# A change to a kernel

A Trainium2 kernel in raw Bass. Each change is traced through the code before it is run; then its result is given, and at the end why.

## The inputs

From the reference program:

~~~python
kernel_name = 'mk_adj_resnorm_d2_adj_r2_ad8b26'
_drawn_inputs = setup_inputs
def setup_inputs(seed: int=0):
    np.random.seed(seed)
    _w = jnp.asarray
    def _rec_inputs():
        import jax
        import jax.numpy as jnp
        _gk = jax.random.key(seed)
        x = -9.806e-05 + 1 * jax.random.normal(jax.random.fold_in(_gk, 1), (4096, 64), jnp.float32)
        _a = jax.random.bernoulli(jax.random.fold_in(_gk, 2), 0.000976562, (4096, 4096))
        _a = jnp.logical_or(_a, jnp.swapaxes(_a, -1, -2))
        _a = jnp.logical_or(_a, jnp.eye(4096, dtype=bool))
        adj = _a.astype(jnp.int32)
        return (x, adj)
    x, adj = _rec_inputs()
    def _L0_gnn_setup():
        import jax, jax.numpy as jnp
        import numpy as np
        ALPHA = 0.2
        NEG_BIG = -9000000000000000.0
        key = jax.random.key(seed)
        k1, k2, k3, k4, k5 = jax.random.split(key, 5)
        N, M, F_in, F_out = (4096, 4096, 64, 64)
        item_embs = jax.random.normal(k1, (N, F_in), dtype=jnp.float32)
        entity_embs = jax.random.normal(k2, (M, F_in), dtype=jnp.float32)
        adj = jax.random.randint(k3, (N, M), 0, 2, dtype=jnp.int32)
        W = jax.random.normal(k4, (F_in, F_out), dtype=jnp.float32)
        a = jax.random.normal(k5, (2 * F_out, 1), dtype=jnp.float32)
        return {'item_embs': item_embs, 'entity_embs': entity_embs, 'adj': adj, 'W': W, 'a': a}
    _L0_gnn_all = _L0_gnn_setup()
    _L0_gnn_in = {k: v for k, v in _L0_gnn_all.items() if k in ('entity_embs', 'W', 'a')}
    del _L0_gnn_all
    def _L1_gnn_setup():
        import jax, jax.numpy as jnp
        import numpy as np
        N = 6144
        IN_C = 64
        OUT_C = 64
        NEG_INF = -1000000000.0
        key = jax.random.key(seed)
        k1, k2, k3, k4 = jax.random.split(key, 4)
        x = jax.random.normal(k1, (N, IN_C), dtype=jnp.float32)
        edge_index = jax.random.randint(k2, (N, N), 0, 2, dtype=jnp.int32)
        weight_w = jax.random.normal(k3, (IN_C, OUT_C), dtype=jnp.float32) * (1.0 / np.sqrt(IN_C))
        weight_a = jax.random.normal(k4, (2 * OUT_C, 1), dtype=jnp.float32) * (1.0 / np.sqrt(OUT_C))
        bias = jnp.zeros((OUT_C,), dtype=jnp.float32)
        return {'x': x, 'edge_index': edge_index, 'weight_w': weight_w, 'weight_a': weight_a, 'bias': bias}
    _L1_gnn_all = _L1_gnn_setup()
    _L1_gnn_in = {k: v for k, v in _L1_gnn_all.items() if k in ('weight_w', 'weight_a', 'bias')}
    del _L1_gnn_all
    return {'x': x, 'adj': adj, 'L0_gnn_entity_embs': _L0_gnn_in['entity_embs'], 'L0_gnn_W': _L0_gnn_in['W'], 'L0_gnn_a': _L0_gnn_in['a'], 'L1_gnn_weight_w': _L1_gnn_in['weight_w'], 'L1_gnn_weight_a': _L1_gnn_in['weight_a'], 'L1_gnn_bias': _L1_gnn_in['bias']}
def setup_inputs(seed=0):
    import zlib
    import numpy as np
    out = dict(_drawn_inputs(seed))
    spreads = {'L1_gnn_bias': (0.0, 0.1)}
    factors = {}
    for name, (base, spread) in spreads.items():
        noise = np.random.default_rng([zlib.crc32(name.encode()), seed]).standard_normal(out[name].shape)
        drawn = base * np.exp(spread * noise) if base else spread * noise
        out[name] = jnp.asarray(drawn.astype(out[name].dtype))
    for name, factor in factors.items():
        out[name] = (out[name] * factor).astype(out[name].dtype)
    return out
~~~

## The kernel

This version passes the check below. Parts that the changes do not touch are left out, as marked.

~~~python
from contextlib import ExitStack
import concourse.bass as bass
from concourse import mybir
F32 = mybir.dt.float32
BF16 = mybir.dt.bfloat16
FP8 = mybir.dt.float8e4
I8 = mybir.dt.int8
I32 = mybir.dt.int32
ALU = mybir.AluOpType
ACT = mybir.ActivationFunctionType
AX = mybir.AxisListType
P = 128
ALPHAS = (0.2, 0.01)
LN_EPS = 1e-5
# ... lines 15 to 21 stand in the diff
    G = 32
    JT = N // P
    chunks = [(l, sum(w[:c]), w[c]) for l, w in enumerate(WIDTHS) for c in range(len(w))]
    NCH = len(chunks)
    NC = len(WIDTHS[0])
    assert all(sum(w) == JT for w in WIDTHS)
    RT = max(max(w) for w in WIDTHS)
    CW = RT * P
    HALF = N // 2
    Q = 4
    QW = N // 2
# ... lines 33 to 47 stand in the diff
    AB = 3
    BANK = 512
    FIRSTS = (0, NC)
    LAST = NCH - 1
    KNOWN = JT - WIDTHS[0][-1]
    PART = WIDTHS[1][0]
    assert 2 * PART <= RT and PART // 2 * P <= 512 and max(w[0] for w in WIDTHS[1:]) == PART
    SPREAD = (NC - 2, NC - 1)
    u_scr = nc.dram_tensor("u_row_scratch", [N], BF16, kind="Internal").ap()
    s_scr = nc.dram_tensor("S_rows_scratch", [2, N], F32, kind="Internal").ap()
    with ExitStack() as ctx:
        def sb(name, shape, dt=F32):
            return ctx.enter_context(nc.sbuf_tensor(name, shape, dt))
        def sem(name):
            return ctx.enter_context(nc.semaphore(name))
# ... lines 63 to 67 left out
        Pm = sb("Pm", [P, PB, CW])
        VE = sb("VE", [P, JT, F])
        X = sb("X", [P, JT, F1])
        junk = sb("junk", [P, 2, QW], I8)
        D = sb("D", [P, 2, RT, P], BF16)
        identf = sb("identf", [P, P])
        identb = sb("identb", [P, P], BF16)
        o = sb("o", [P, RT, F1])
        tAB = sb("tAB", [P, RT * (F1 + F)])
        tA = tAB[:, 0:RT * F1].rearrange("p (r f) -> p r f", f=F1)
        tB = tAB[:, RT * F1:].rearrange("p (r f) -> p r f", f=F)
# ... lines 79 to 86 stand in the diff
        ones = sb("ones", [P, G])
        onesb = sb("onesb", [P, P], BF16)
        totW = sb("totW", [P, F1])
# ... lines 90 to 105 left out
        rden, tot1, mean, tot2, var, rstd, mhalf = (
# ... lines 107 to 118 left out
        prod = Pm[:, 0:2, :].rearrange("p a b -> p (a b)").rearrange("p (n f) -> p n f", f=F)
        xprod = S_row[:, :, :].rearrange("p a b -> p (a b)").rearrange("p (n f) -> p n f", f=F)
        arep = tB[0:F, :, :].rearrange("p a b -> p (a b)").rearrange("p (k m) -> p k m", m=P)
# ... lines 122 to 132 stand in the diff
        scr_written, out_written = sem("scr_written"), sem("out_written")
# ... lines 134 to 140 stand in the diff
            sem(n) for n in ("udiag_done", "uspread_done", "u_saved"))
        uT_ready, uT_turned, uT_saved = (
            sem(n) for n in ("uT_ready", "uT_turned", "uT_saved"))
# ... lines 144 to 150 stand in the diff
        tanh_done, compared, max_done, D_ready = sem("tanh_done"), sem("compared"), sem("max_done"), sem("D_ready")
# ... lines 152 to 159 stand in the diff
        block = ctx.enter_context(nc.Block())
        def layer(C):
            return chunks[C][0]
        def at(what, C):
            table = IN_FIRST if C == NC else IN_LAYER_1 if layer(C) else IN_LAST if C == NC - 1 else AFTER_WIDE
            return table.get(what)
        def R(C):
            return chunks[C][2]
        def xcols(C):
            return slice(chunks[C][1], chunks[C][1] + chunks[C][2])
        def rows(C):
# ... lines 171 to 173 left out
        def segments(C):
            if C == NC:
                first_spread = rows(SPREAD[0]).start
                ends = [0, first_spread // 2, first_spread, KNOWN * P, N]
            elif C == NC + 1:
                ends = [0, QW, KNOWN * P, N]
# ... lines 180 to 193 stand in the diff
                        users += [("rows", C - 1)] + [("u", C - 1)] * (C - 1 in SPREAD)
                users += [("step", JT * C + J)]
        users += [("sums", LAST)]
        place = {user: n for n, user in enumerate(users)}
        def buf(what, number):
            return place[what, number] % ZB
        def wait_buf(eng, what, number):
# ... lines 201 to 207 stand in the diff
        for C in range(NCH):
            may = [k for k in range(JT * C, JT * (C + 1)) if place["step", k] >= ZB
                   and users[place["step", k] - ZB][0] == "step" and users[place["step", k] - ZB][1] >= JT * C]
            n = SEEDS[layer(C)][C - FIRSTS[layer(C)]]
# ... lines 212 to 219 left out
        def wait_v(eng, H):
            by_act = sum(h // 2 in ACT_TILES for h in range(H + 1))
            if H // 2 in ACT_TILES:
                eng.wait_ge(tanh_done, by_act)
            else:
                eng.wait_ge(compared, H + 1 - by_act)
        def wait_S(eng, C):
            if C < 2:
                eng.wait_ge(S_first_landed[C], 16)
            else:
                eng.wait_ge(S_landed[C % 2], 16 * (C // 2))
# ... lines 231 to 240 left out
        def halves_at(C, J):
            if C + 1 >= NC:
                return []
            first, end = max(AHEAD, 2 * chunks[C + 1][1]), 2 * (chunks[C + 1][1] + R(C + 1))
            return [h for h in range(first, end) if (h - first) * 27 // (end - first) == J]
# ... lines 246 to 264 stand in the diff
            return [(nxt, i // 2, i % 2) for i in range(n) if i * 29 // n + 1 == J]
        EXT_T, EXT_S = (0, slice(0, 2)), (1, slice(2, 3))
        def ext_places(event):
            n, cols = event
            w = cols.stop - cols.start
            return w, acc[0:w, 0, 0:P], acc[:, 0, 2 * P + 4 * n:2 * P + 4 * n + w]
        def chain(eng, sem_, count):
            def link(ins):
                count[0] += 1
                ins.then_inc(sem_, 1)
                eng.wait_ge(sem_, count[0])
# ... lines 276 to 335 left out
        def epilogue(eng, ns, link, C, sums=None, squares=None, inverse=None):
            n = R(C)
            b3 = [P, n, F]
            xs = X[:, xcols(C), 0:F]
            h, tAf, tBf = o[:, 0:n, 0:F], tA[:, 0:n, 0:F], tB[:, 0:n, :]
            def per_row(t):
                return t.unsqueeze(2).broadcast_to(b3)
            def per_feature(t):
                return t.unsqueeze(1).broadcast_to(b3)
            eng.wait_ge(totW_saved, layer(C) + 1)
            eng.wait_ge(proj_done, C + 1)
            eng.wait_ge(D_ready, flags_of(C))
            link(ns.tensor_tensor(tA[:, 0:n, :], flag[:, C % 2, 0:n].unsqueeze(2).broadcast_to([P, n, F1]),
                                  totW[:, :].unsqueeze(1).broadcast_to([P, n, F1]), ALU.mult))
            eng.wait_ge(o_saved, C + 1)
            if C == NC:
                eng.wait_ge(weights_done, 1)
# ... lines 353 to 355 left out
            ns.tensor_tensor(o[:, 0:n, :], o[:, 0:n, :], tA[:, 0:n, :], ALU.add).then_inc(flag_added, 1)
            if C == LAST:
                reciprocal(C)
            eng.wait_ge(rden_done, C + 1)
# ... lines 360 to 388 stand in the diff
        def reciprocal(C):
            nc.vector.wait_ge(flag_added, C + 1)
            nc.vector.reciprocal(rden[:, 0:R(C)], o[:, 0:R(C), F]).then_inc(rden_done, 1)
        @block.gpsimd
        def _(pool):
            link = chain(pool, pool_chain, [0])
            g = nc.gpsimd
            g.memset(identf[:, :], 0.0).then_inc(ident_done, 1)
            g.memset(W1p[:, :], 0.0).then_inc(memsets, 1)
            g.memset(totW[:, F:F1], float(N)).then_inc(memsets, 1)
            g.memset(ones[:, :], 1.0).then_inc(memsets, 1)
# ... lines 400 to 405 left out
            g.memset(mhalf[:, :], -0.5).then_inc(memsets, 1)
            g.memset(X[:, :, F:F1], 1.0).then_inc(memsets, 1)
            pool.wait_ge(ident_done, 1)
# ... lines 409 to 416 stand in the diff
            pool.wait_ge(S_first_written, 16)
            for C in range(2):
# ... lines 419 to 425 stand in the diff
            for half in range(2):
                g.tensor_copy(W1p[:, half * F1 + F:(half + 1) * F1], identf[:, (half + 1) * F - 1:(half + 1) * F])\
                    .then_inc(W1p_done, 1)
            pool.wait_ge(norm2_done, 1)
# ... lines 430 to 435 stand in the diff
                    epilogue(pool, g, link, C, inverse=inverse)
        @block.scalar
        def _(act):
            a = nc.scalar
            act.dma_start(wraw[:, 1, :], W1).then_inc(w_loaded, 16)
# ... lines 441 to 453 stand in the diff
                             bias=tanh_bias[:, :], scale=40.0, saturate=False).then_inc(tanh_done, 1)
            def save_rows(C):
# ... lines 456 to 462 left out
                a.activation(rowsS[0:R(C), :], zps[0:R(C), buf("rows", C), BANK:BANK + P], ACT.Copy)\
                    .then_inc(rows_saved, 1)
            def save_u(g, sl):
                act.wait_ge(uspread_done, g + 1)
                a.activation(u_row[:, sl], u_bank(g)[:, 0:sl.stop - sl.start], ACT.Copy).then_inc(u_saved, 1)
            def save_spread_u(C):
                act.wait_ge(uspread_done, JT // GT + C - SPREAD[0] + 1)
                act.wait_ge(max_done, 2 * JT)
                a.activation(u_row[:, rows(C)], zps[:, buf("u", C), 0:R(C) * P], ACT.Copy).then_inc(u_saved, 1)
            def weigh_parts():
# ... lines 473 to 481 stand in the diff
                    act.wait_ge(flag_added, NC)
                a.activation(totW[:, 0:F], zps[:, buf("totals W", l), 0:F], ACT.Copy)\
                    .then_inc(totW_saved, 1)
            def save_acc(C):
                act.wait_ge(pv_done, JT * (C + 1))
                if 1 <= C <= NC:
                    act.wait_ge(uS_ready, C + 1)
                if C > NC:
# ... lines 490 to 499 stand in the diff
                groups = R(C) // n * G
                a.activation(acc_dens[0:groups, 0:n * P], acc[0:groups, 1, 0:n * P], ACT.Copy)\
                    .then_inc(acc_saved, 1)
            def save_o(C):
                act.wait_ge(proj_done, C + 1)
                if C:
                    act.wait_ge(new_done, C)
# ... lines 507 to 509 left out
                if C == NC:
                    for s in range(2):
                        last = a.activation(o[:, :, :].rearrange("p (part r) f -> p part r f", part=2)
# ... lines 513 to 515 left out
                    last.then_inc(o_saved, 1)
                    return
                if layer(C):
                    for s in range(2):
                        last = a.activation(o[:, s * h:(s + 1) * h, :], z[:, 0:h * 2 * P]
                                            .rearrange("p (r c) -> p r c", c=2 * P)[:, :, s * F1:(s + 1) * F1], ACT.Copy)
                    last.then_inc(o_saved, 1)
                    return
                for s in range(2):
                    a.activation(o[:, s * h:(s + 1) * h, 0:F], z[:, 0:h * P]
                                 .rearrange("p (r s f) -> p s r f", s=2, f=F)[:, s], ACT.Copy)
                a.activation(o[:, 0:R(C), F].rearrange("p (q r) -> p r q", r=n),
# ... lines 528 to 535 stand in the diff
            for g in range(JT // GT):
                save_u(g, slice(g * GT * P, (g + 1) * GT * P))
            for H in range(SETUP_AT, AHEAD):
                convert(H)
            for C in range(NCH):
                act.wait_ge(ebias_done, 3 + 3 * (C >= NC) + 3 * (C > NC))
                wait_S(act, C)
                for J in range(JT):
                    k = JT * C + J
                    if C:
# ... lines 546 to 549 left out
                        if J == at("elu", C):
                            elu_exp(C - 1)
                        if layer(C - 1) == 0 and J == at("rows", C) + 1:
# ... lines 553 to 561 stand in the diff
                    if C == NC and J == KNOWN:
                        weigh_parts()
# ... lines 564 to 566 left out
                    for n in seeds_at.get(k, []):
                        wait_buf(act, "step", n)
                        a.activation(zps[:, buf("step", n), 0:R(C) * P], S_row[:, C % 2, 0:R(C) * P], ACT.Relu,
                                     bias=ntau_col[:, layer(C), n % JT:n % JT + 1]).then_inc(seed_done, 1)
# ... lines 571 to 574 left out
                    if k >= PB:
                        act.wait_ge(pv_done, k - PB + 1)
                    a.activation(Pm[:, k % PB, 0:R(C) * P], zps[:, buf("step", k), 0:R(C) * P], ACT.Exp,
                                 bias=ebias[:, layer(C), int(seeded(k)), J:J + 1])\
# ... lines 579 to 582 left out
        def _(dve):
# ... lines 584 to 586 left out
            dve.wait_ge(w_loaded, 96)
# ... lines 588 to 592 left out
            for q in range(4):
                last = d.tensor_copy(pick[:, q:q + 1], identf[:, q * G:q * G + 1])
            last.then_inc(pick_done, 1)
            dve.wait_ge(wT_turned, 1)
            d.tensor_copy(wT, zps[0:F, 0:2, 0:F]).then_inc(wT_saved, 1)
            dve.wait_ge(wbc_done, 1)
            d.tensor_copy(wbc[:, :, :], zps[:, 1, BANK:BANK + 4 * F].rearrange("p (k f) -> p k f", f=F))\
                .then_inc(wbc_saved, 1)
            dve.wait_ge(wbc_saved, 1)
# ... lines 602 to 607 stand in the diff
                    link(d.tensor_reduce(ext[:, 0:1], t_col[:, :], AX.X, ALU.max))
                    link(d.tensor_reduce(ext[:, 1:2], t_col[:, :], AX.X, ALU.min))
                if cols.stop == 3:
                    link(d.tensor_reduce(ext[:, 2:3], s_col[:, :], AX.X, ALU.min))
                negated = slice(max(cols.start, 1), cols.stop)
                d.tensor_scalar(ext[:, negated], ext[:, negated], -1.0, None, ALU.mult).then_inc(ext_done, 1)
            def ext_max(event):
                n, cols = event
# ... lines 616 to 620 left out
            def ext_in(event):
                n, cols = event
# ... lines 623 to 635 left out
            def t_columns(l, cols):
                al = ALPHAS[l]
                link(d.tensor_scalar(tau_col[:, l, cols], t_col[:, cols], 1.0 - al, None, ALU.mult))
                d.tensor_scalar(ntau_col[:, l, cols], t_col[:, cols], al - 1.0, None, ALU.mult).then_inc(ebias_done, 1)
# ... lines 640 to 646 left out
            def norms():
                link(d.tensor_tensor(wsq, wbc[:, 2:4, :], wbc[:, 2:4, :], ALU.mult))
                link(d.tensor_reduce(norm2[:, :], wsq, AX.X, ALU.add))
                d.tensor_scalar(norm2[:, :], norm2[:, :], 1.01 * F, 1.0, ALU.mult, ALU.add).then_inc(norm2_done, 1)
            def bounds():
                dve.wait_ge(bound_done, 1)
                g = bound[:, 1:2], bound[:, 1:2], bound[:, 0:1]
# ... lines 654 to 662 stand in the diff
                                ALU.is_gt, ALU.subtract, saturate=False).then_inc(compared, 1)
            maxima = [0]
            def row_max(C, r, q):
                at = maxima[0]
                maxima[0] += 1
                rt = chunks[C][1] + r
                cols = segments(C)[q]
# ... lines 670 to 673 left out
                if C in (NC, NC + 1):
                    for c in range(NC):
                        if cols.start < rows(c).stop and rows(c).start < cols.stop:
                            if c in SPREAD:
                                dve.wait_ge(u_saved, JT // GT + c - SPREAD[0] + 1)
# ... lines 679 to 686 left out
            def row_terms(C, qs):
                l, xc, n = layer(C), xcols(C), R(C)
# ... lines 689 to 697 left out
            def write_diagonals(C, first):
                for r in range(R(C)):
                    last = d.tensor_scalar(D[:, C % 2, first + r, :], identb[:, :], g8[:, r:r + 1], None, ALU.mult)
# ... lines 701 to 717 left out
            def second_diagonals():
# ... lines 719 to 724 left out
                for part in range(2):
                    last = d.tensor_tensor(part_weight[:, part * PART:(part + 1) * PART], g_least[:, :],
                                           g_parts[:, part, :], ALU.subtract)
                last.then_inc(parts_done, 1)
            def u_diagonals(C):
                n = R(C)
                dve.wait_ge(turned, JT * (C + 1))
                dve.wait_ge(uS_ready, C + 2)
                d.tensor_tensor(D[:, C % 2, 0:n, :], identb[:, :].unsqueeze(1).broadcast_to([P, n, P]),
# ... lines 734 to 745 stand in the diff
                link(d.tensor_reduce(t_col[:, xc], tB[:, 0:R(C), :], AX.X, ALU.add))
                dve.wait_ge(uS_turned, C + 1)
                d.tensor_scalar(uS[:, 0, 0:R(C)], t_col[:, xc], uoff[:, 1:2], None, ALU.add)
# ... lines 749 to 754 left out
            d.tensor_scalar(uS[:, 0, :], t_col[:, :], uoff[:, 0:1], None, ALU.add).then_inc(uT_ready, 1)
            dve.wait_ge(uT_turned, 1)
            d.tensor_copy(rowsU[:, :], acc[0:JT, 1, 3 * P:4 * P]).then_inc(uT_saved, 1)
# ... lines 758 to 766 left out
            for n in range(2 * R(0)):
                if n == 1:
                    dve.wait_ge(uS_turned, 1)
                    d.tensor_copy(rowsS[:, :], acc[0:JT, 1, 0:P]).then_inc(rows_saved, 1)
# ... lines 771 to 777 left out
            for C in range(NCH):
                wait_S(dve, C)
                nxt = C + 1
# ... lines 781 to 787 stand in the diff
                        if J == at("squares", C):
                            squares(C - 1)
                        if J == at("scores", C):
                            scores(C - 1)
                            if C - 1 in SPREAD:
                                cols = slice(0 if C == NC - 1 else KNOWN, xcols(C - 1).stop)
# ... lines 794 to 800 left out
                    if not seeded(k):
                        dve.wait_ge(turned, k + 1)
# ... lines 803 to 810 stand in the diff
                    if C == NC and J == at("second", C):
                        second_diagonals()
                    for piece in pieces_at(C, J):
# ... lines 814 to 818 left out
        def _(pe):
            t = nc.tensor
            pe.wait_ge(w_loaded, 96)
            pe.wait_ge(ident_done, 2)
            for l in range(2):
                last = t.transpose(zps[0:F, l, 0:F], wraw[:, l, :], identf[0:F, 0:F])
            last.then_inc(wT_turned, 1)
            pe.wait_ge(arep_done, 4)
            pe.wait_ge(wT_saved, 1)
            for k in range(4):
                last = t.matmul(zps[:, 1, BANK + k * F:BANK + (k + 1) * F], arep[:, k, :], wT[:, k // 2, :],
# ... lines 830 to 838 left out
            def spread_u_rows(g):
                if g >= 2 * ZB:
                    pe.wait_ge(u_saved, g - 2 * ZB + 1)
                for i in range(GT):
                    n = g * GT + i
                    last = t.matmul(u_bank(g)[:, i * P:(i + 1) * P], identb[0:JT, n:n + 1].broadcast_to([JT, P]),
                                    rowsU[:, :], start=True, stop=True)
                last.then_inc(uspread_done, 1)
            def spread_u(C):
                pe.wait_ge(udiag_done, C - SPREAD[0] + 1)
                wait_buf(pe, "u", C)
                for r in range(0, R(C), GT):
                    last = t.matmul(zps[:, buf("u", C), r * P:(r + GT) * P], onesb[:, :],
                                    D[:, C % 2, r:r + GT, :].rearrange("p n m -> p (n m)"), start=True, stop=True)
                last.then_inc(uspread_done, 1)
            def turn_ext(event):
                n, cols = event
                w, turned_ext, spread = ext_places(event)
                pe.wait_ge(ext_done, n + 1)
                t.transpose(turned_ext, ext[:, cols], identf[:, :]).then_inc(ext_turned, 1)
            def spread_ext(event):
                n, cols = event
                w, turned_ext, spread = ext_places(event)
# ... lines 862 to 877 stand in the diff
                z = buf("sums", C)
# ... lines 879 to 885 stand in the diff
                for r in range(R(C) // 2):
                    t.matmul(zps[:, z, r * P:(r + 1) * P], acc_sums[:, r * P:(r + 1) * P],
                             identf[:, :], start=True, stop=True)
                n, groups = group_tiles(C), R(C) // group_tiles(C)
                for r in range(n):
                    last = t.matmul(zps[:, z, BANK + r * 4:BANK + r * 4 + groups],
                                    acc_dens[0:groups * G, r * P:(r + 1) * P], pick[0:groups * G, 0:groups],
                                    start=True, stop=True)
                last.then_inc(proj_done, 1)
            def product(k):
                C, J = k // JT, k % JT
                if J == 0:
                    if C == 0:
                        pe.wait_ge(rows_saved, 1)
                    else:
                        pe.wait_ge(acc_saved, C)
                pe.wait_ge(exp_done, k + 1)
# ... lines 903 to 912 stand in the diff
                w = group_tiles(C) * P
                for q in range(R(C) * P // w):
                    last = t.matmul(acc[q * G:(q + 1) * G, 1, 0:w], ones[:, :],
                                    Pm[:, k % PB, q * w:(q + 1) * w], start=first, stop=end)
                last.then_inc(pv_done, 1)
# ... lines 918 to 921 left out
            t.transpose(acc[0:JT, 1, 3 * P:4 * P], uS[:, 0, 0:JT], identf[:, :]).then_inc(uT_turned, 1)
# ... lines 923 to 926 left out
            pe.wait_ge(uS_ready, 1)
            t.transpose(acc[0:JT, 1, 0:P], uS[:, 1, 0:JT], identf[:, :]).then_inc(uS_turned, 1)
# ... lines 929 to 943 stand in the diff
                            project(C - 1)
                        if J == at("rows", C):
# ... lines 946 to 948 left out
                    second = C == NC and J >= KNOWN
# ... lines 950 to 953 left out
                    else:
                        wait_buf(pe, "step", k)
                    for r in range(R(C)):
                        last = t.matmul(zps[:, buf("step", k), r * P:(r + 1) * P],
# ... lines 958 to 981 left out
~~~

## The check

Each version is built for the chip and then run in the instruction-level simulator with its race detector on. The run must end, and the outputs must be finite and agree with the reference within bounds. A version can fail by a data race, a semaphore race, a deadlock, NaN or inf, wrong values, a read of memory that it has not written, or a refusal by the build. The simulator fills memory that was never written with NaN and refuses most reads of bytes that still belong to an earlier tile.

## Change 1, to the kernel above

~~~diff
--- before.py
+++ after.py
@@ -15,7 +15,7 @@
 ONE_AS_INT8, HALF_AS_INT8 = 56.0, 48.0
 MASK_MARGIN = 60.0
 WIDTHS = ((4, 8, 8, 8, 4), (4, 8, 8, 8, 4))
-SEEDS = ((29, 28, 28, 16, 24), (26, 18, 18, 10, 0))
+SEEDS = ((29, 28, 28, 16, 26), (26, 18, 18, 10, 0))
 def build(nc, x, adj, E, W0, a0, W1, a1, bias, out):
     N, F = x.shape
     F1 = F + 1
@@ -33,15 +33,16 @@
     BY_ACT = (slice(0, 4), slice(4, 12, 2), slice(20, 28, 4))
     ACT_TILES = {rt for tiles in BY_ACT for rt in range(JT)[tiles]}
     AHEAD = 2 * (WIDTHS[0][0] + 1)
-    EARLY_J = 4
     SEED_AHEAD = 2
     LAG = 2
     SETUP_AT = 2
-    SAVE_ACC, PROJECT, SAVE_O, RECIPROCAL = 1, 3, 4, 7
-    AFTER_WIDE = dict(elu=11, sums=14, squares=18, scores=24, rows=26)
-    IN_LAST = dict(elu=10, sums=13, squares=17, scores=21, rows=22)
-    IN_FIRST = dict(elu=9, sums=11, squares=14, scores=17, rows=19, maxima=22, second=24, totals=21)
-    IN_LAYER_1 = dict(sums=14, squares=19)
+    SAVE_ACC, PROJECT, SAVE_O, TOTALS_W = 1, 3, 4, 5
+    AFTER_WIDE = dict(reciprocal=7, elu=10, sums=13, squares=17, scores=22, rows=25)
+    IN_LAST = dict(reciprocal=6, elu=9, sums=13, squares=17, scores=21, rows=23)
+    IN_FIRST = dict(reciprocal=6, elu=8, sums=10, squares=13, scores=15, rows=17, maxima=19, second=21)
+    IN_LAYER_1 = dict(reciprocal=7, sums=13, squares=18)
+    BEHIND_FIRST = 2
+    EARLY = (4, 5, 7, 8, 9, 10, 11, 12, 14, 15, 18, 19, 22, 24)
     GT = 4
     PB = 3
     ZB = 3
@@ -79,8 +80,6 @@
         acc_sums = tAB[:, 0:CW // 2]
         acc_dens = tAB[:, CW // 2:CW // 2 + 2 * P]
         wbc = sb("wbc", [P, 4, F])
-        bias_bc = sb("bias_bc", [P, F])
-        W1d = sb("W1d", [F, F])
         W1p = sb("W1p", [P, 2 * F1])
         W1_first = sb("W1_first", [P, F])
         pick = sb("pick", [P, 4])
@@ -122,11 +121,13 @@
         wraw = o[0:F, 0:2, 0:F]
         wT = tA[0:F, 0:2, 0:F]
         wsq = tB[:, 0:2, :]
-        colsum = tA[:, 7, 0:F]
-        totrep = tAB[0:F, 0:P]
+        ONES_AT = PART * P
+        SUMS = PART // 2 * P + 1
+        assert all(w[0] == PART and 2 * w[0] <= RT for w in WIDTHS)
+        totrep = tAB[F:2 * F, RT * (F1 + F) - 2 * P:]
         zps = ctx.enter_context(nc.psum_tensor("zps", [P, ZB, CW], F32))
         acc = ctx.enter_context(nc.psum_tensor("acc", [P, 2, BANK], F32))
-        w_loaded, b_loaded, e_loaded, x_loaded = sem("w_loaded"), sem("b_loaded"), sem("e_loaded"), sem("x_loaded")
+        w_loaded, e_loaded, x_loaded = sem("w_loaded"), sem("e_loaded"), sem("x_loaded")
         adj_landed = [sem(f"adj_landed{b}") for b in range(AB)]
         S_landed = [sem("S_landed0"), sem("S_landed1")]
         u_landed = [sem(f"u_landed{c}") for c in range(NC)]
@@ -134,7 +135,7 @@
         memsets, ident_done, bias_set = sem("memsets"), sem("ident_done"), sem("bias_set")
         arep_done, wT_turned, wT_saved = sem("arep_done"), sem("wT_turned"), sem("wT_saved")
         wbc_done, wbc_saved, pick_done = sem("wbc_done"), sem("wbc_saved"), sem("pick_done")
-        W1d_loaded, W1p_loaded, W1p_done = sem("W1d_loaded"), sem("W1p_loaded"), sem("W1p_done")
+        W1p_loaded, W1p_done = sem("W1p_loaded"), sem("W1p_done")
         S_first_written = sem("S_first_written")
         S_first_landed = [sem("S_first_landed0"), sem("S_first_landed1")]
         udiag_done, uspread_done, u_saved = (
@@ -144,7 +145,7 @@
         ext_done, ext_turned, ext_diag_done, ext_spread, ebias_done = (
             sem(n) for n in ("ext_done", "ext_turned", "ext_diag_done", "ext_spread", "ebias_done"))
         uS_ready, uS_turned, rows_saved = sem("uS_ready"), sem("uS_turned"), sem("rows_saved")
-        colsum_done, tot_done, totrep_saved = sem("colsum_done"), sem("tot_done"), sem("totrep_saved")
+        ones_set, totrep_saved = sem("ones_set"), sem("totrep_saved")
         totW_done, totW_saved = sem("totW_done"), sem("totW_saved")
         norm2_done, bound_done = sem("norm2_done"), sem("bound_done")
         parts_done, weights_done = sem("parts_done"), sem("weights_done")
@@ -152,8 +153,9 @@
         turned, z_done, exp_done, pv_done = sem("turned"), sem("z_done"), sem("exp_done"), sem("pv_done")
         seed_done = sem("seed_done")
         acc_saved, proj_done, o_saved = sem("acc_saved"), sem("proj_done"), sem("o_saved")
-        flag_added, rden_done, min_done, elu_done = sem("flag_added"), sem("rden_done"), sem("min_done"), sem("elu_done")
-        y_done, tot1_done, sq_done, tot2_done = sem("y_done"), sem("tot1_done"), sem("sq_done"), sem("tot2_done")
+        flag_added, rden_done, elu_in = sem("flag_added"), sem("rden_done"), sem("elu_in")
+        negative_done, elu_done = sem("negative_done"), sem("elu_done")
+        y_done, mean_done, sq_done, var_done = sem("y_done"), sem("mean_done"), sem("sq_done"), sem("var_done")
         rstd_done, new_done = sem("rstd_done"), sem("new_done")
         sprod_done, tprod_done = sem("sprod_done"), sem("tprod_done")
         dve_chain, pool_chain = sem("dve_chain"), sem("pool_chain")
@@ -180,14 +182,11 @@
             else:
                 ends = [0, QW, N]
             return [slice(a, b) for a, b in zip(ends, ends[1:])]
-        TOTALS_IN = (0, NC)
-        TOTALS_AT = (1, IN_FIRST["totals"])
         users = []
         for C in range(NCH):
             for J in range(JT):
-                if C in TOTALS_IN:
-                    first = TOTALS_AT[layer(C)]
-                    users += [("totals", layer(C))] * (J == first + 1) + [("totals W", layer(C))] * (J == first + 4)
+                if C - 1 in FIRSTS:
+                    users += [("totals W", layer(C))] * (J == TOTALS_W)
                 if C:
                     users += [("sums", C - 1)] * (J == PROJECT)
                     if J == at("rows", C):
@@ -201,7 +200,7 @@
             n = place[what, number]
             if n >= ZB:
                 what, number = users[n - ZB]
-                eng.wait_ge({"step": exp_done, "sums": o_saved, "rows": rows_saved, "totals": totrep_saved,
+                eng.wait_ge({"step": exp_done, "sums": o_saved, "rows": rows_saved,
                              "totals W": totW_saved, "u": u_saved}[what],
                             {"rows": number + 2, "u": JT // GT + number - SPREAD[0] + 1}.get(what, number + 1))
         seeded_steps = set()
@@ -246,19 +245,16 @@
         def pieces_at(C, J):
             nxt = C + 1
             if C == NC - 1:
-                early = [(NC + 1, r, 0) for r in range(R(NC + 1))]
-                for q in range(2):
-                    for r in range(R(NC)):
-                        early.insert(3 * (q * R(NC) + r) // 2, (NC, r, q))
-                n = len(early)
+                early = [(NC, r, q) for q in range(2) for r in range(R(NC))] + [(NC + 1, r, 0) for r in range(R(NC + 1))]
                 late = [(NC, r, 2) for r in range(R(NC))]
-                return [piece for i, piece in enumerate(early) if EARLY_J + i * 17 // n == J] + \
-                       [piece for i, piece in enumerate(late) if at("rows", C) + 3 + i == J]
+                return [piece for piece, step in zip(early, EARLY) if step == J] + \
+                       [piece for i, piece in enumerate(late) if at("rows", C) + 2 + i == J]
             if C == NC:
                 n = R(nxt)
-                return [(nxt, r, 1) for r in range(n) if 1 + r * 18 // n == J] + \
+                open_ = [(nxt, r, 0) for r in range(len(EARLY) - 2 * R(NC), n)] + [(nxt, r, 1) for r in range(n)]
+                return [piece for i, piece in enumerate(open_) if 1 + i * 18 // len(open_) == J] + \
                        [(NC, r, 3) for r in range(R(NC)) if at("maxima", C) + r // 2 == J] + \
-                       [(nxt, r, 2) for r in range(n) if at("second", C) + r * 5 // n == J]
+                       [(nxt, r, 2) for r in range(n) if at("second", C) + 1 + r * 7 // n == J]
             if nxt == NCH:
                 return []
             n = 2 * R(nxt)
@@ -360,29 +356,24 @@
             link(ns.tensor_tensor(h, h, per_row(rden[:, 0:n]), ALU.mult))
             if C == 0:
                 eng.wait_ge(x_loaded, 16)
-            link(ns.tensor_tensor(tBf, h, xs, ALU.add))
             if layer(C) == 0:
-                ns.tensor_scalar(tAf, tBf, 0.0, -3.0e38, ALU.min, ALU.max).then_inc(min_done, 1)
-                eng.wait_ge(min_done, C + 1)
-                link(ns.tensor_tensor(tBf, tBf, tAf, ALU.subtract))
+                ns.tensor_tensor(tBf, h, xs, ALU.add).then_inc(elu_in, 1)
+                eng.wait_ge(negative_done, C + 1)
+                link(ns.tensor_tensor(tBf, tBf, tAf, ALU.add))
                 link(ns.tensor_tensor(tBf, tBf, xs, ALU.add))
                 eng.wait_ge(elu_done, C + 1)
-                link(ns.tensor_scalar(h, h, 1.0, -1.0, ALU.mult, ALU.add))
                 ns.tensor_tensor(tBf, tBf, h, ALU.add).then_inc(y_done, 1)
             else:
-                if C == NC:
-                    eng.wait_ge(b_loaded, 16)
-                ns.tensor_tensor(tBf, tBf, per_feature(bias_bc[:, :]), ALU.add).then_inc(y_done, 1)
+                ns.tensor_tensor(tBf, h, xs, ALU.add).then_inc(y_done, 1)
             if C == LAST:
                 sums(C)
-            eng.wait_ge(tot1_done, C + 1)
-            link(ns.tensor_scalar(mean[:, 0:n], tot1[:, 0:n], -1.0 / F, 0.0, ALU.mult, ALU.add))
+            eng.wait_ge(mean_done, C + 1)
             link(ns.tensor_tensor(tBf, tBf, per_row(mean[:, 0:n]), ALU.add))
             ns.tensor_tensor(tAf, tBf, tBf, ALU.mult).then_inc(sq_done, 1)
             (squares if C == LAST else inverse)(C)
             eng.wait_ge(rstd_done, C + 1)
             ns.tensor_tensor(xs if layer(C) == 0 else tBf, tBf, per_row(rstd[:, 0:n]), ALU.mult).then_inc(new_done, 1)
-            if layer(C) == 0:
+            if layer(C) == 0 and C not in SPREAD:
                 eng.wait_ge(new_done, C + 1)
                 ns.tensor_tensor(tAf, xs, per_feature(wbc[:, 2, :]), ALU.mult).then_inc(sprod_done, 1)
                 ns.tensor_tensor(tBf, xs, per_feature(wbc[:, 3, :]), ALU.mult).then_inc(tprod_done, 1)
@@ -409,8 +400,7 @@
             g.affine_select(out=identf[:, :], in_=identf[:, :], compare_op=ALU.not_equal, fill=1.0,
                             base=0, pattern=[[-1, P]], channel_multiplier=1).then_inc(ident_done, 1)
             def inverse(C):
-                pool.wait_ge(tot2_done, C + 1)
-                link(g.tensor_scalar(var[:, 0:R(C)], tot2[:, 0:R(C)], 1.0 / F, LN_EPS, ALU.mult, ALU.add))
+                pool.wait_ge(var_done, C + 1)
                 g.tensor_tensor(rstd[:, 0:R(C)], var[:, 0:R(C)], mhalf[:, 0:R(C)], ALU.pow).then_inc(rstd_done, 1)
             pool.wait_ge(rows_saved, 1)
             pool.dma_start(s_scr[0, :].rearrange("(n m) -> n m", m=P), rowsS[:, :]).then_inc(S_first_written, 16)
@@ -419,7 +409,7 @@
                 pool.dma_start(S_row[:, C, 0:R(C) * P], s_scr[0:1, rows(C)].broadcast_to([P, R(C) * P]))\
                     .then_inc(S_first_landed[C], 16)
             pool.wait_ge(memsets, 5)
-            pool.wait_ge(W1p_loaded, 48)
+            pool.wait_ge(W1p_loaded, 80)
             for half in range(2):
                 at, cols = slice(half * F, half * F + F - 1), slice(half * F1, half * F1 + F)
                 link(g.tensor_tensor(W1p[at, cols], W1p[at, cols], W1_first[at, :], ALU.subtract))
@@ -430,6 +420,9 @@
             link(g.tensor_tensor(norm_inv[:, :], norm2[:, :], mhalf[:, 0:2], ALU.pow))
             g.tensor_tensor(bound[:, :], norm2[:, :], norm_inv[:, :], ALU.mult).then_inc(bound_done, 1)
             for C in range(NCH):
+                if C == NC - 2:
+                    pool.wait_ge(pv_done, JT * C + JT)
+                    g.memset(Pm[:, :, ONES_AT:ONES_AT + 1], 1.0).then_inc(ones_set, 1)
                 if C == LAST:
                     inverse(C)
                 else:
@@ -441,13 +434,12 @@
             for k in range(2):
                 act.dma_start(acol[:, 2 + k:3 + k], a1[k * F:(k + 1) * F, :]).then_inc(w_loaded, 16)
             act.wait_ge(memsets, 1)
-            act.dma_start(W1d[:, :], W1).then_inc(W1d_loaded, 16)
             for half in range(2):
                 act.dma_start(W1p[half * F:half * F + F - 1, half * F1:half * F1 + F], W1[1:F, :])\
                     .then_inc(W1p_loaded, 16)
+                act.dma_start(W1p[half * F + F - 1:half * F + F, half * F1:half * F1 + F],
+                              bias.rearrange("(one f) -> one f", one=1)).then_inc(W1p_loaded, 16)
             act.dma_start(W1_first[:, :], W1[0:1, :].broadcast_to([P, F])).then_inc(W1p_loaded, 16)
-            act.dma_start(bias_bc[:, :], bias.rearrange("(one f) -> one f", one=1).broadcast_to([P, F]))\
-                .then_inc(b_loaded, 16)
             def convert(H):
                 act.wait_ge(adj_landed[H % AB], 16 * (H // AB + 1))
                 a.activation(v[:, H // 2, H % 2 * HALF:(H % 2 + 1) * HALF], adj_in[:, H % AB, :], ACT.Tanh,
@@ -473,9 +465,12 @@
                 act.wait_ge(parts_done, 1)
                 a.activation(part_weight[:, :], part_weight[:, :], ACT.Exp).then_inc(weights_done, 1)
             def save_totals(l):
-                act.wait_ge(tot_done, l + 1)
-                a.activation(totrep, zps[0:F, buf("totals", l), 0:1].broadcast_to([F, P]), ACT.Copy)\
-                    .then_inc(totrep_saved, 1)
+                act.wait_ge(acc_saved, FIRSTS[l] + 1)
+                for part in range(1 + l):
+                    last = a.activation(totrep[:, part * P:(part + 1) * P],
+                                        tAB[F:2 * F, (part + 1) * SUMS - 1:(part + 1) * SUMS].broadcast_to([F, P]),
+                                        ACT.Copy)
+                last.then_inc(totrep_saved, 1)
             def save_totals_W(l):
                 act.wait_ge(totW_done, l + 1)
                 if l:
@@ -490,10 +485,11 @@
                     act.wait_ge(out_written, stored(C - 1))
                 w, n = R(C) // 2 * P, group_tiles(C)
                 if C == NC:
-                    a.activation(acc_sums[:, 0:2 * w].rearrange("p (part i) -> p part i", part=2), acc[:, :, 0:w],
+                    a.activation(tAB[:, 0:2 * SUMS].rearrange("p (part i) -> p part i", part=2), acc[:, :, 0:SUMS],
                                  ACT.Copy).then_inc(acc_saved, 1)
                     return
-                sums = a.activation(acc_sums[:, 0:w], acc[:, 0, 0:w], ACT.Copy)
+                cols = SUMS if C == 0 else w
+                sums = a.activation(acc_sums[:, 0:cols], acc[:, 0, 0:cols], ACT.Copy)
                 if layer(C):
                     sums.then_inc(acc_saved, 1)
                     return
@@ -528,8 +524,10 @@
                              z[:, BANK:BANK + 4 * n].rearrange("p (r q) -> p r q", q=4)[:, :, 0:groups],
                              ACT.Copy).then_inc(o_saved, 1)
             def elu_exp(C):
-                act.wait_ge(min_done, C + 1)
-                a.activation(o[:, 0:R(C), 0:F], tA[:, 0:R(C), 0:F], ACT.Exp).then_inc(elu_done, 1)
+                act.wait_ge(elu_in, C + 1)
+                a.activation(tA[:, 0:R(C), 0:F], tB[:, 0:R(C), :], ACT.Relu, scale=-1.0).then_inc(negative_done, 1)
+                act.wait_ge(negative_done, C + 1)
+                a.activation(o[:, 0:R(C), 0:F], tA[:, 0:R(C), 0:F], ACT.Exp, scale=-1.0).then_inc(elu_done, 1)
             act.wait_ge(bias_set, 1)
             for H in range(SETUP_AT):
                 convert(H)
@@ -553,9 +551,9 @@
                             save_rows(C - 1)
                             if C - 1 in SPREAD:
                                 save_spread_u(C - 1)
-                    if C in TOTALS_IN and J == TOTALS_AT[layer(C)] + 2:
+                    if C - 1 in FIRSTS and J == PROJECT:
                         save_totals(layer(C))
-                    if C in TOTALS_IN and J == TOTALS_AT[layer(C)] + 5:
+                    if C - 1 in FIRSTS and J == TOTALS_W + 1:
                         save_totals_W(layer(C))
                     if C == NC and J == KNOWN - SEED_AHEAD:
                         act.wait_ge(ebias_done, 9)
@@ -602,6 +600,7 @@
             dve.wait_ge(e_loaded, 16)
             link(d.tensor_tensor(prod, VE[:, :, :], wbc[:, 1, :].unsqueeze(1).broadcast_to([P, JT, F]), ALU.mult))
             link(d.tensor_reduce(t_col[:, :], prod, AX.X, ALU.add))
+            d.memset(Pm[:, :, ONES_AT:ONES_AT + 1], 1.0).then_inc(ones_set, 1)
             def ext_out(event):
                 n, cols = event
                 if cols.start == 0:
@@ -654,9 +653,6 @@
                 link(d.tensor_scalar(uoff[:, 1:2], bound[:, 1:2], 1.0, None, ALU.add))
                 t_scalars(1, g)
                 s_scalars(1, g)
-            def column_totals(l):
-                V = (VE, X)[l]
-                d.tensor_reduce(colsum, V[:, :, 0:F].rearrange("p n f -> p f n"), AX.X, ALU.add).then_inc(colsum_done, 1)
             def compare(H):
                 dve.wait_ge(adj_landed[H % AB], 16 * (H // AB + 1))
                 d.tensor_scalar(v[:, H // 2, H % 2 * HALF:(H % 2 + 1) * HALF], adj_in[:, H % AB, :], 0.0, 0.5,
@@ -734,12 +730,21 @@
                                 uS[:, 0, 0:n].unsqueeze(2).broadcast_to([P, n, P]), ALU.mult).then_inc(udiag_done, 1)
             def sums(C):
                 dve.wait_ge(y_done, C + 1)
-                d.tensor_reduce(tot1[:, 0:R(C)], tB[:, 0:R(C), :], AX.X, ALU.add).then_inc(tot1_done, 1)
+                link(d.tensor_reduce(tot1[:, 0:R(C)], tB[:, 0:R(C), :], AX.X, ALU.add))
+                d.tensor_scalar(mean[:, 0:R(C)], tot1[:, 0:R(C)], -1.0 / F, None, ALU.mult).then_inc(mean_done, 1)
             def squares(C):
                 dve.wait_ge(sq_done, C + 1)
-                d.tensor_reduce(tot2[:, 0:R(C)], tA[:, 0:R(C), 0:F], AX.X, ALU.add).then_inc(tot2_done, 1)
+                link(d.tensor_reduce(tot2[:, 0:R(C)], tA[:, 0:R(C), 0:F], AX.X, ALU.add))
+                d.tensor_scalar(var[:, 0:R(C)], tot2[:, 0:R(C)], 1.0 / F, LN_EPS, ALU.mult, ALU.add)\
+                    .then_inc(var_done, 1)
             def scores(C):
                 xc = xcols(C)
+                if C in SPREAD:
+                    xs = X[:, xc, 0:F]
+                    per_feature = [wbc[:, k, :].unsqueeze(1).broadcast_to([P, R(C), F]) for k in (2, 3)]
+                    dve.wait_ge(new_done, C + 1)
+                    d.tensor_tensor(tA[:, 0:R(C), 0:F], xs, per_feature[0], ALU.mult).then_inc(sprod_done, 1)
+                    d.tensor_tensor(tB[:, 0:R(C), :], xs, per_feature[1], ALU.mult).then_inc(tprod_done, 1)
                 dve.wait_ge(sprod_done, C + 1)
                 link(d.tensor_reduce(s_col[:, xc], tA[:, 0:R(C), 0:F], AX.X, ALU.add))
                 dve.wait_ge(tprod_done, C + 1)
@@ -781,7 +786,7 @@
                 for J in range(JT):
                     k = JT * C + J
                     if C:
-                        if J == RECIPROCAL:
+                        if J == at("reciprocal", C) + BEHIND_FIRST * (C - 1 in FIRSTS):
                             reciprocal(C - 1)
                         if J == at("sums", C):
                             sums(C - 1)
@@ -803,8 +808,6 @@
                         z = zps[:, buf("step", k), 0:R(C) * P]
                         d.scalar_tensor_tensor(z, S_row[:, C % 2, 0:R(C) * P], tau_col[:, layer(C), J:J + 1], z,
                                                ALU.max, ALU.add).then_inc(z_done, 1)
-                    if C in TOTALS_IN and J == TOTALS_AT[layer(C)]:
-                        column_totals(layer(C))
                     for H in halves_at(C, J):
                         if H // 2 not in ACT_TILES:
                             compare(H)
@@ -862,16 +865,16 @@
                 pe.wait_ge(ext_diag_done, n + 1)
                 t.matmul(spread, ones[0:w, 0:1].broadcast_to([w, P]), ext_diag[0:w, 0:w], start=True, stop=True)\
                     .then_inc(ext_spread, 1)
-            def totals(l):
-                pe.wait_ge(colsum_done, l + 1)
-                wait_buf(pe, "totals", l)
-                t.matmul(zps[0:F, buf("totals", l), 0:1], colsum, ones[:, 0:1], start=True, stop=True)\
-                    .then_inc(tot_done, 1)
             def totals_W(l):
                 pe.wait_ge(totrep_saved, l + 1)
                 wait_buf(pe, "totals W", l)
-                t.matmul(zps[:, buf("totals W", l), 0:F], totrep, (identf[0:F, 0:F], W1d[:, :])[l],
-                         start=True, stop=True).then_inc(totW_done, 1)
+                if l:
+                    pe.wait_ge(W1p_done, 2)
+                for part in range(1 + l):
+                    last = t.matmul(zps[:, buf("totals W", l), 0:F], totrep[:, part * P:(part + 1) * P],
+                                    (identf[F:2 * F, F:2 * F], W1p[F:2 * F, F1:F1 + F])[l],
+                                    start=part == 0, stop=part == l)
+                last.then_inc(totW_done, 1)
             def project(C):
                 pe.wait_ge(acc_saved, C + 1)
                 wait_buf(pe, "sums", C)
@@ -879,7 +882,8 @@
                 if layer(C):
                     pe.wait_ge(W1p_done, 2)
                     for r in range(R(C) // 2 * (1 + (C == NC))):
-                        last = t.matmul(zps[:, z, r * 2 * P:r * 2 * P + 2 * F1], acc_sums[:, r * P:(r + 1) * P],
+                        at = r * P + int(C == NC and r >= PART // 2)
+                        last = t.matmul(zps[:, z, r * 2 * P:r * 2 * P + 2 * F1], tAB[:, at:at + P],
                                         W1p[:, :], start=True, stop=True)
                     last.then_inc(proj_done, 1)
                     return
@@ -903,10 +907,13 @@
                 V, w = (VE[:, J, :], X[:, J, 1:F1])[layer(C)], R(C) // 2 * P
                 second = C == NC and J >= KNOWN
                 first, end = J == KNOWN * second, J == JT - 1 or (C == NC and J == KNOWN - 1)
+                if C in FIRSTS and J == 0:
+                    pe.wait_ge(ones_set, layer(C) + 1)
                 for s in range(2):
+                    cols = SUMS if C in FIRSTS else w
                     for f in range(0, F, G):
-                        last = t.matmul(acc[s * F + f:s * F + f + G, int(second), 0:w], V[:, f:f + G],
-                                        Pm[:, k % PB, s * w:(s + 1) * w], start=first, stop=end)
+                        last = t.matmul(acc[s * F + f:s * F + f + G, int(second), 0:cols], V[:, f:f + G],
+                                        Pm[:, k % PB, s * w:s * w + cols], start=first, stop=end)
                 if layer(C):
                     last.then_inc(pv_done, 1)
                     return
@@ -929,15 +936,12 @@
             turn_ext(EXT_S)
             spread_ext(EXT_S)
             pe.wait_ge(pick_done, 1)
-            pe.wait_ge(W1d_loaded, 16)
             pe.wait_ge(u_saved, JT // GT)
             for C in range(NCH):
                 pe.wait_ge(D_ready, diagonals_of(C))
                 for J in range(JT):
                     k = JT * C + J
-                    if C in TOTALS_IN and J == TOTALS_AT[layer(C)] + 1:
-                        totals(layer(C))
-                    if C in TOTALS_IN and J == TOTALS_AT[layer(C)] + 4:
+                    if C - 1 in FIRSTS and J == TOTALS_W:
                         totals_W(layer(C))
                     if C:
                         if J == PROJECT:
~~~

### Trace

1. Hunks, in order.
- SEEDS[0][4] goes from 24 to 26.
- Schedule slots move; new are TOTALS_W=5, per-table "reciprocal", BEHIND_FIRST=2, EARLY.
- bias_bc and W1d go.
- ONES_AT=512, SUMS=257; totrep moves to partitions 64..127, last 256 columns of tAB; colsum goes.
- Semaphores: new ones_set, elu_in, negative_done, mean_done, var_done; gone b_loaded, W1d_loaded, colsum_done, tot_done, min_done, tot1_done, tot2_done.
- users drops "totals"; "totals W" sits at C=1 and 6, J=5.
- pieces_at redistributes row_max pieces.
- epilogue: ELU split with ScalarE, no bias add, mean from DVE, products skipped for SPREAD.
- Pool: inverse waits var_done; W1p_loaded 80; memset of Pm column 512 at C=3.
- ACT: bias row DMA into W1p; save_totals reads tAB; save_acc copies SUMS columns; elu_exp is Relu then Exp.
- DVE: memset of Pm column 512; sums, squares, scores extended; column_totals removed.
- PE: totals removed; totals_W, project, product widened.

2. Constants: N=4096, JT=32, NC=5, NCH=10, RT=8, CW=1024, PART=4, FIRSTS=(0,5), SPREAD=(3,4), KNOWN=28. tAB has 8·129=1032 columns: tA is 0..519, tB is 520..1031, totrep is 776..1031, inside tB rows r=4..7.

3. First memset. `d.memset(Pm[:, :, ONES_AT:ONES_AT + 1], 1.0)` touches column 512 of slots 0, 1, 2. `prod` aliases slots 0 and 1; its writer and its `tensor_reduce` are both `link`ed, so DVE has waited for their completion. Exp for chunk 0 writes columns 0..511 only. Chunk 1 (width 1024) overwrites column 512 of slot k%3 after `act.wait_ge(pv_done, k - PB + 1)`, which covers product k−3, the last reader of that slot. PE waits `ones_set` 1 at C=0, J=0. Any later use of `prod` would stand in lines left out.

4. Second memset. Pool runs it before epilogue(3), after `pool.wait_ge(pv_done, JT * C + JT)` = 128: every chunk-3 product, and through `exp_done` every chunk-3 Exp, is complete. Chunk 4 has R=4: Exp writes 0..511, sums read s·256+0..255, denominators stay within 512. Chunk 5 reads the column after `ones_set` 2; increment 1 precedes pv_done 128, so value 2 has one meaning. Chunk 6 overwrites behind pv_done. No cycle: pv_done 128 needs chunk 3 steps and the first two of chunk 4, which rest on epilogue(2).

5. Widened product. s=0 reads columns 0..256 (the extra column is Exp data, giving junk on partitions 0..63); s=1 reads 256..512, so acc column 256 on partitions 64..127 holds Σ V over rows. 257 fp32 fit one bank, and each quadrant has its own `start`. For C=5 bank 0 takes J<28, bank 1 J≥28; both parts are summed in totals_W. `spread` in ext_places uses acc columns 256.. of bank 0; product(0) waits `rows_saved` 1, and product(160) waits `acc_saved` 5, as before; how the ext events tie to these waits is in lines left out.

6. save_acc. C=0 writes tAB 0..256, acc_dens is 512..767: disjoint. The acc_sums copy carries no increment in layer 0; `acc_saved` comes from the next ScalarE activation, and the Trainium skill, PSUM — Partial Sum Buffer, states that the ScalarE queue is strict FIFO. C=5 writes 0..513; project reads at 0, 128, 257, 385, matching part 1 starting at 257. The indices hold.

7. save_totals reads tAB column 256 (and 513 for l=1) after `acc_saved` 1 or 6, and writes totrep 776..903 (to 1031 for l=1). Can the epilogue overwrite column 256 first? Its first write to tA waits `totW_saved` layer+1, which follows totW_done, which follows totrep_saved. That closes the read.

8. Does totrep clash with tB users? Epilogue(0) and (5) use tB[0:4] = 520..775, below 776. At C=6, J=3 the earlier users of 776.. are epilogue(3) and scores(3); save_acc(4) waited `uS_ready` 5, raised by DVE after the linked reduce of tB in scores(3). At C=1, `arep` lives on partitions 0..63 and `wsq` in 520..647. Epilogue(1) and (6) write tB rows 4..7 only after `totW_saved`, hence after PE's read. Disjoint or ordered throughout.

9. totals_W. Both operands start at partition 64 with K=64, M=128; one group, `start` on part 0. For l=1: X[:, J, 1:65] totals end with the ones column, equal to N, so row 63 of W1p (bias) gives N·bias, and division by N returns bias. In project the same row multiplies the denominator, so bias survives normalisation. `W1p_done` 2 is waited.

10. W1p loads: 2+2+1 DMAs give 80, the full count Pool waits for. The bias rows are partitions 63 and 127; the subtract covers half·64..+62 only, and the copies write column F of each half. The DMAs follow `act.wait_ge(memsets, 1)` as the other W1p loads do.

11. Deadlock at chunk 1? users: steps 32–34, sums 0, steps 35, 36, totals W 0, step 37. totals W waits o_saved 1 (ACT J=4), which waits proj_done 1 only. save_totals at ACT J=3, PE J=5, save_totals_W at ACT J=6. Step 39 waits totW_saved: PE has passed it at ACT J=6; a seed for step 39 is excluded by `may`, and a seed for step 38 waits exp 36. DVE reciprocal(0) at J=9 waits flag_added, which needs totW_saved, which needs ACT J=6 and DVE steps below 9. For chunk 6, save_totals_W(1) waits `flag_added` 5, long past; reciprocal(5) sits at J=9. No cycle appears.

12. SEEDS[0][4]=26: in chunk 4 step 128's predecessor lies outside; excluded are steps 0, 1, 2 (earlier chunk), 5 (behind sums), 25 and 26 (behind rows, u): 32−6=26 candidates, exactly 26. Chunk 1 loses 0, 1, 2, 5, 7(6 shares none), 27: users give step 37 behind step 35, step 36 behind 34, step 37... recount: behind sums 0 is totals W; behind totals W is step 39. Excluded 0, 1, 2, 7, 27 leaves 27 against n=28. Recheck: step 32+2 is behind step 31, step 35 behind step 33; so 0, 1, 2 fall. The selection lines 212–219 are left out, so whether n may exceed len(may) is not visible; before the change chunk 1 excluded 0, 1, 2, 5, 28, also 27 against 28, so the count is unchanged by this diff.

13. ELU: h1=h+xs in tB; tA=relu(−h1); tB+tA=max(h1,0); o=exp(min(h1,0)). The dropped −1 is constant per row and cancels in the mean subtraction. Pool's write of tB waits negative_done (Relu's read done); Exp writes o after elu_in, after Pool read h; Exp's read of tA ends before elu_done, ahead of the square.

14. mean and var: the previous reads by Pool precede y_done and sq_done of the next chunk. At LAST `link` and waits sit on DVE with counts C+1. scores for SPREAD waits new_done; sprod counts stay one per chunk in order (Pool 1–3, DVE 4–5). tA and tB were last read before new_done.

15. pieces_at: zip keeps 14 of 16; open_ takes r=6,7 of q=0 plus eight q=1, at J=1..17. late at 25..28, after scores 21 and rows 23. Chunk 5: q=3 at 19, 20, second at 21, q=2 at 22..28. Every piece is scheduled once. u_saved 10 comes at ACT J=18, before 19. ebias 9 at ACT J=26 follows scores at 15.

16. No fault was found on the printed lines. The riskiest new access is Pool's memset of Pm column 512, closed by `pool.wait_ge(pv_done, JT * C + JT)` and `pe.wait_ge(ones_set, layer(C) + 1)`. A residual risk is a race on acc column 256 or a cycle in the shifted schedule. The forecast is a pass.

Verdict before the run: it passes the check (chance of passing: 66 in 100).

### Result

The version passed the check. It also gave the right result on a Trainium2 chip.

## Why change 1 passed

A near version read memory that it had not written, or went out of bounds:

~~~text
RuntimeError: Attempt to read data for psum tensor acc (id: 2) accessed memory that's partially uninitialized
~~~

From that version to this one:

~~~diff
--- before.py
+++ after.py
@@ -911,5 +911,5 @@
                     pe.wait_ge(ones_set, layer(C) + 1)
                 for s in range(2):
-                    cols = SUMS if s == 1 and C in FIRSTS else w
+                    cols = SUMS if C in FIRSTS else w
                     for f in range(0, F, G):
                         last = t.matmul(acc[s * F + f:s * F + f + G, int(second), 0:cols], V[:, f:f + G],
~~~

The easiest place to break is the widened sum in `acc`. For C=0 and C=NC, `save_acc` now copies `SUMS` = 257 columns on all 128 partitions (`acc[:, 0, 0:cols]`, `acc[:, :, 0:SUMS]`). The rule comes from the message: the simulator refuses a read of PSUM bytes that were never written.

`cols = SUMS if C in FIRSTS else w` keeps it right. Both halves write column 256: s=1 the totals from the ones column (Pm column 512) on partitions 64..127, s=0 an unused sum over Pm column 256 on partitions 0..63. `save_totals` and `totals_W` take only partitions `F:2 * F`.

The near version widened only s=1, leaving column 256 on partitions 0..63 unwritten by `product`. The message names `acc` but no instruction. The likely read is the C=NC copy of bank 1: in bank 0 `spread_ext(EXT_T)` writes columns 256..257 on all partitions, while on partitions 0..63 the printed bank-1 writes lie in columns 0..255 (denominators, the `uS` turn, the s=0 product from J=28 on) and, on partitions 0..31, 384..511.

In the earlier kernel the copy was `w` = 256 wide, exactly what both halves wrote. On a chip the stale column would likely go unused, since `project` reads tAB at 0, 128, 257 and 385 and skips columns 256 and 513; not run.

The trace in hindsight. The forecast was right. Steps 5 and 6 decided it: s=0 writes junk into column 256 on partitions 0..63, and the copy is SUMS wide; the trace never joined the two as a coverage check.

Step 11 holds: totals W sits behind sums 0, step 39 sits behind totals W and is excluded by `may`, and steps 37 and 38 sit behind steps 35 and 36.

Step 12 misplaces two steps of chunk 4: with rows and u at J=23, the steps behind them are 24 and 25, not "25 and 26"; the count of 26 stands. Its recount for chunk 1 is right: 0, 1, 2, 7 and 27 are excluded, leaving 27, and before the change 0, 1, 2, 5 and 28 were.

Steps 3, 5 and 12 rested on left-out lines. The passes settle the column-256 and schedule-cycle doubts for these runs.

To carry over. When a PSUM evacuation copy is widened by a column, check that the matmuls write that column on every partition and in every bank the copy reads, even where only half the partitions carry a useful value.
